# A change to a kernel

A Trainium2 kernel in raw Bass. Each change is traced through the code before it is run; then its result is given, and at the end why.

## The inputs

From the reference program:

~~~python
kernel_name = 'mk_vit_tower_d1_tok_img768_r4_4915f4'
~~~

The reference program's inputs, by name, type and shape:

~~~text
x: float32 [4, 3, 64, 64]
L0_tok_W0: float32 [64, 48]
L0_tok_b0: float32 [64]
L0_tok_W1: float32 [64, 192]
L0_tok_b1: float32 [64]
L0_tok_W2: float32 [64, 768]
L0_tok_b2: float32 [64]
L0_tok_Wf: float32 [192, 192]
L0_tok_bf: float32 [192]
L0_tok_idx0: int32 [4096]
L0_tok_idx1: int32 [1024]
L0_tok_idx2: int32 [256]
L0_attn_W_qkv: float32 [2304, 192]
L0_attn_W_out: float32 [192, 768]
L0_ffn_Wr: float32 [192, 8]
L0_ffn_w1: float32 [8, 192, 768]
L0_ffn_w3: float32 [8, 192, 768]
L0_ffn_w2: float32 [8, 768, 192]
L0_ffn_s1: float32 [192, 768]
L0_ffn_s3: float32 [192, 768]
L0_ffn_s2: float32 [768, 192]
~~~

## The kernel

This version passes the check below. Parts that the changes do not touch are left out, as marked.

~~~python
from contextlib import ExitStack
import numpy as np
import concourse.bass as bass
from concourse import mybir
ALU = mybir.AluOpType
ACT = mybir.ActivationFunctionType
AX = mybir.AxisListType
F32 = mybir.dt.float32
F32R = mybir.dt.float32r
I32 = mybir.dt.int32
BF16 = mybir.dt.bfloat16
P = 128
B = 4
CH = 3
GP = 16
EMB = 64
N1, C1 = 1024, 12
N2, C2 = 256, 48
X12 = 8 * B * C1 + 2 * B * C2
TOK = 256
N = B * TOK
NT = N // P
D = 192
KC = 2
TAIL = D - P
DW = P + 2 * TAIL
PLANES = 3
HEADS = 12
DH = 64
INNER = HEADS * DH
PAIRS = HEADS // 2
AHEAD = PAIRS // 2
LOGIT_GAIN = 8.0
EXPERTS = 8
FF = 768
FM = FF // P
CAP = 320
CT = (P, P, CAP - 2 * P)
SLOTS = EXPERTS * CAP
DROPPED = 8192.0
SHARED_CHUNK = 512
EW = 32 + EXPERTS
RSQRT_START = float(0x5F3759DF)
RW = DW + 2
INIT_ROWS = 5
TRASH = N
LN_EPS = 1e-5
W13 = 2 * FF
def vit_tower(nc, ins, out):
    with ExitStack() as ctx:
        def sem(name):
            return ctx.enter_context(nc.semaphore(name))
        def sb(name, shape, dt=F32, where=ctx):
            return where.enter_context(nc.sbuf_tensor(name, shape, dt))
        slots_in = nc.dram_tensor("slots_in", [SLOTS, RW], F32, kind="Internal").ap()
        bank = ctx.enter_context(nc.psum_tensor("bank", [P, 8, 512], F32))
        ident = sb("ident", [P, P])
# ... lines 58 to 65 left out
        w2e = sb("w2e", [P, 2, FM, D])
# ... lines 67 to 141 left out
        sc_t = sb("sc_t", [P, N], F32R, ranking)
# ... lines 143 to 145 left out
        he = sb("he", [P, FM, CAP], F32, late)
        xd = sb("xd", [P, 2, 3, RW], F32, late)
        wn = sb("wn", [P, 2, 3, 2], F32, late)
        xd_hi = sb("xd_hi", [P, KC, CAP], F32R, late)
        xd_lo = sb("xd_lo", [P, KC, CAP], F32R, late)
        ye = sb("ye", [P, 2, 3, D], F32, late)
# ... lines 152 to 170 left out
        added = [sem("added_0"), sem("added_1")]
# ... lines 172 to 206 left out
        pool_hi = sem("pool_hi")
        pool_lo = sem("pool_lo")
        reg_waited = sem("reg_waited")
        raw_split = sem("raw_split")
        xn2_ready = sem("xn2_ready")
        xs1_ready = sem("xs1_ready")
        x2t_done = sem("x2t_done")
        x2_hi_ready = sem("x2_hi_ready")
        x2_lo_ready = sem("x2_lo_ready")
        wr_split = sem("wr_split")
        logits_done = sem("logits_done")
        lsh_ready = sem("lsh_ready")
        ex_ready = sem("ex_ready")
        topk_ready = sem("topk_ready")
        late_zeroed = sem("late_zeroed")
        sct_done = sem("sct_done")
        sct_copied = sem("sct_copied")
        sc_lo_ready = sem("sc_lo_ready")
        rank_rows = sem("rank_rows")
        rank_read = sem("rank_read")
        noh_ready = sem("noh_ready")
        wins_counted = sem("wins_counted")
        count_read = sem("count_read")
        slot_ready = sem("slot_ready")
        gu_done = sem("gu_done")
        gate_ready = sem("gate_ready")
        hid_ready = sem("hid_ready")
        xdt_done = sem("xdt_done")
        xd_hi_ready = sem("xd_hi_ready")
        xd_lo_ready = sem("xd_lo_ready")
        ye_done = sem("ye_done")
        ye_copied = sem("ye_copied")
        ys_done = sem("ys_done")
        ys_read = sem("ys_read")
        onehot = we[:].rearrange("p a c n -> p (a c n)")
        wq_raw = (w2e[:].rearrange("p a m d -> p (a m d)"), wq_rest[:])
        STEPS = ["t2", "o2", "i2_0", "i2_1", "t1", "o1", "t0_0", "a_0", "t0_1a", "a_1a", "t0_1b", "a_1b"]
        STEP = {s: i + 1 for i, s in enumerate(STEPS)}
        FUSED_AT = (((2, 0), (2, 1), (3, 0), (3, 1)), ((6, 0), (1, 0), (3, 0), (3, 1)))
        HI_PIECES, LO_PIECES = 4, 3
        NPRE, NGAP = 4, 5
        X2_BANK = (6, 7, 6, 1)
        MSTEPS = [(c, m) for c in range(N // SHARED_CHUNK) for m in range(FM)]
        GROUPS = ((0, 1), (2, 3), (4,), (5,), (6,), (7,))
        COUNT_BANK = (None, 7, 7, 7, 7, 0, 2, 0)
        OUT_BANK = (6, 4, 5, 7)
        def gate_bank(n):
            if n < NGAP:
                return 4 + 2 * (n % 2)
            return 4 + 2 * (n - NGAP) % 3
        def up_bank(n):
            if n < NGAP:
                return 5 + 2 * (n % 2)
            return 4 + (2 * (n - NGAP) + 1) % 3
        block = ctx.enter_context(nc.Block(no_gpsimd_drain=True))
        @block.sync
        def _(sp):
            sp.dma_start(idx0[:], ins["idx0"]).then_inc(idx_in, 16)
# ... lines 265 to 278 left out
            def load_slots(e, par):
                full = slots_in[bass.ds(e * CAP, 2 * P), :].rearrange("(t p) d -> p t d", p=P)
                sp.dma_start(xd[:, par, 0:2, :], full).then_inc(xd_in[par], 16)
                sp.dma_start(xd[0:CT[2], par, 2, :], slots_in[bass.ds(e * CAP + 2 * P, CT[2]), :]).then_inc(xd_in[par], 16)
            def load_up(e, par):
                sp.wait_ge(raw_split, e + 2)
                sp.dma_start(raw[:, 1 - par], ins["w13"][bass.ds(e + 2, 1)].rearrange("o p c -> (o p) c")).then_inc(raw_in[1 - par], 16)
            def load_down(e, par):
                sp.wait_ge(ye_done, 3 * e + 3)
                sp.dma_start(w2e[:, par], ins["w2"][bass.ds(e + 2, 1)].rearrange("o p m d -> (o p) m d")).then_inc(w2e_in[par], 16)
            load_slots(0, 0)
            load_slots(1, 1)
# ... lines 291 to 309 left out
        def _(pool):
            nc.gpsimd.memset(empty[:], 0.0).then_inc(empty_ready, 1)
            pool.wait_ge(idx_in, 16)
            for half in range(2):
                for g in range(GP):
# ... lines 315 to 317 left out
            def hi_piece(n, dst, q):
                w = KC * W13 // HI_PIECES
                cols = slice(q * w, (q + 1) * w)
                x = nc.gpsimd.tensor_scalar(dst[:, 0:2].rearrange("p c n -> p (c n)")[:, cols], raw[:, n % 2, cols], 1.0, 0.0, ALU.mult, ALU.add)
                if q == HI_PIECES - 1:
                    x.then_inc(pool_hi, 1)
            def lo_piece(n, dst, q):
                w = W13 // LO_PIECES
                cols = slice(q * w, (q + 1) * w)
                if q == 0:
                    pool.wait_ge(pool_hi, n + 1)
                x = nc.gpsimd.tensor_tensor(dst[:, 2, cols], raw[:, n % 2, cols], dst[:, 0, cols].bitcast(F32), ALU.subtract)
                if q == LO_PIECES - 1:
                    x.then_inc(pool_lo, 1)
            def tail_piece(n, dst, q):
                w = W13 // LO_PIECES
                cols = slice(q * w, (q + 1) * w)
                if q == 0:
                    pool.wait_ge(pool_lo, n + 1)
                x = nc.gpsimd.tensor_tensor(dst[TAIL:P, 1, cols], raw[TAIL:P, n % 2, W13 + q * w:W13 + (q + 1) * w],
                                            dst[TAIL:P, 1, cols].bitcast(F32), ALU.subtract)
                if q == LO_PIECES - 1:
                    x.then_inc(raw_split, 1)
            def split_between(n, dst, first, dma):
                for q in range(HI_PIECES + 2 * LO_PIECES):
                    pool.wait_ge(norm_done, first + q)
                    if q < HI_PIECES:
                        hi_piece(n, dst, q)
                    elif q < HI_PIECES + LO_PIECES:
                        lo_piece(n, dst, q - HI_PIECES)
                    else:
                        tail_piece(n, dst, q - HI_PIECES - LO_PIECES)
                    if dma is not None:
                        load_piece(q)
            pool.wait_ge(xn_ready, 1)
            pool.wait_ge(first_raw_in[0], 16)
            for q in range(HI_PIECES):
                hi_piece(0, ws[:], q)
            for q in range(LO_PIECES):
                lo_piece(0, ws[:], q)
            for q in range(LO_PIECES):
                tail_piece(0, ws[:], q)
            pool.wait_ge(raw_split, 1)
            pool.wait_ge(picked, 3)
            pieces = [(raw[:, 0, q * W13 // 2:(q + 1) * W13 // 2], ins["w13"][1][:, q * W13 // 2:(q + 1) * W13 // 2], second_raw_in)
                      for q in range(2 * KC)]
# ... lines 364 to 368 left out
            def load_piece(i):
                dst, src, landed = pieces[i]
                nc.gpsimd.dma_start(dst, src).then_inc(landed, 16)
            pool.wait_ge(empty_ready, 2)
            pool.wait_ge(first_raw_in[1], 16)
            split_between(1, we[:, 0], HEADS, True)
            pool.wait_ge(raw_split, 2)
            assert len(pieces) == HI_PIECES + 2 * LO_PIECES
            for e in range(2):
                nc.gpsimd.dma_start(w2e[:, e], ins["w2"][e]).then_inc(first_w2e_in, 16)
            pool.wait_ge(second_raw_in, 16 * 2 * KC)
            split_between(2, we[:, 1], 2 * HEADS, None)
            pool.wait_ge(raw_split, 3)
            pool.wait_ge(xn2_ready, NT)
            nc.gpsimd.memset(oh[:], 0.0).then_inc(late_zeroed, 1)
            nc.gpsimd.memset(score[:], 0.0).then_inc(late_zeroed, 1)
            nc.gpsimd.memset(sc_t[:].bitcast(F32), 0.0).then_inc(late_zeroed, 1)
            nc.gpsimd.memset(oh_t[:].bitcast(F32), 0.0).then_inc(late_zeroed, 1)
            pool.wait_ge(slots_empty, 16 * SLOTS // (P * INIT_ROWS))
            pool.wait_ge(xs1_ready, 1)
            for i, tiles in enumerate(GROUPS):
                pool.wait_ge(slot_ready, i + 1)
                for t in tiles:
                    for k in range(2):
                        nc.gpsimd.indirect_dma_start(out=slots_in, out_offset=bass.IndirectOffsetOnAxis(ap=slot[:, k, t:t + 1], axis=0),
                                                     in_=xs[:, k, t, :], in_offset=None, bounds_check=SLOTS - 1,
                                                     oob_is_err=False).then_inc(scattered, 16)
            def add_rows(e, par, before=None):
                if before is not None:
                    pool.wait_ge(added[1 - par], before)
                for s, rows in enumerate(CT):
                    pool.wait_ge(ye_copied, 3 * e + s + 1)
                    pool.sem_inc(reg_waited, 1)
                    nc.gpsimd.indirect_dma_start(out=out, out_offset=bass.IndirectOffsetOnAxis(ap=wn[0:rows, par, s, 1:2].bitcast(I32), axis=0),
                                                 in_=ye[0:rows, par, s, :], in_offset=None,
                                                 compute_op=ALU.add).then_inc(added[par], 16)
            def next_hi(e, par, landed):
                pool.wait_ge(raw_in[1 - par], 16 * landed)
                pool.wait_ge(gu_done, len(MSTEPS) + FM * e + FM)
                pool.sem_inc(reg_waited, 1)
                nc.gpsimd.tensor_scalar(we[:, par, 0:2].rearrange("p c n -> p (c n)"), raw[:, 1 - par], 1.0, 0.0, ALU.mult, ALU.add).then_inc(pool_hi, 1)
            next_hi(0, 0, 1)
            pool.wait_ge(trash_zeroed, 16)
            pool.wait_ge(out_base, 16 * NT)
            add_rows(0, 0)
            next_hi(1, 1, 1)
            add_rows(1, 1, 48)
# ... lines 416 to 421 left out
            add_rows(EXPERTS - 1, 1, 48 * EXPERTS // 2)
            pool.wait_ge(added[1], 48 * EXPERTS // 2)
        @block.tensor
        def _(pe):
            mm = nc.tensor.matmul
            def product(dst, w, x_hi, x_lo):
                mm(dst, w[:, 2], x_hi[:, 0], start=True, stop=False)
                mm(dst, w[:, 0], x_lo[:, 0], start=False, stop=False)
                mm(dst, w[:, 1], x_lo[:, 1], start=False, stop=False)
                mm(dst, w[:, 1], x_hi[:, 1], start=False, stop=False)
                return mm(dst, w[:, 0], x_hi[:, 0], start=False, stop=True)
            def product_by_token(dst, x_hi, x_lo, w):
                mm(dst, x_hi[:, 0], w[:, 2], start=True, stop=False)
                mm(dst, x_lo[:, 0], w[:, 0], start=False, stop=False)
                mm(dst, x_lo[:, 1], w[:, 1], start=False, stop=False)
                mm(dst, x_hi[:, 1], w[:, 1], start=False, stop=False)
                return mm(dst, x_hi[:, 0], w[:, 0], start=False, stop=True)
# ... lines 439 to 463 left out
            for half in range(2):
                mm(bank[0:EMB, 6 + half, :], o2s[:], i2m[:, half], start=True, stop=True).then_inc(pe_tok, 1)
            pe.wait_ge(picks, 2)
            for half in range(2):
# ... lines 468 to 491 left out
            def turn_half(half, first, end):
                for b in range(first, end):
                    t = nc.tensor.transpose(bank[0:GP * CH, half, b * P:(b + 1) * P], s0[:, half, b], ident[:])
                t.then_inc(pe_tok, 1)
            def level_0(half, first, end, turned_half):
                pe.wait_ge(tok_copied, STEP[turned_half])
                mm(bank[0:EMB, 4 + half, first * P:end * P], w0t[:], x0t[:, half, first:end].rearrange("p b t -> p (b t)"),
                   start=True, stop=True).then_inc(pe_tok, 1)
            def fuse(half, images):
                for b in images:
                    bk, place = FUSED_AT[half][b]
                    dst = bank[:, bk, place * D:(place + 1) * D]
                    mm(dst, cat_a[:, half, b], wft[:, 0], start=True, stop=False)
                    t = mm(dst, cat_b[:, half, b], wft[0:EMB + 1, 1], start=False, stop=True)
                t.then_inc(fused, 1)
# ... lines 507 to 519 left out
            def turn_x(b):
                pe.wait_ge(xn_ready, b + 1)
                for c in range(KC):
                    for half in range(2):
                        t = nc.tensor.transpose(bank[:, 6, c * TOK + half * P:c * TOK + (half + 1) * P],
                                                xn[:, half, c * P:(c + 1) * P], ident[:])
                t.then_inc(xt_done, 1)
            def project(col):
                product(bank[:, 4, 0:TOK], wq[:, :, col:col + P], xt_hi, xt_lo).then_inc(proj_done, 1)
            def project_q(b, p, first=False):
                if not first:
                    pe.wait_ge(k_ready, PAIRS * b + p)
                if p == 0:
                    pe.wait_ge(xt_lo_ready, b + 1)
                project(p * P)
            def project_k(b, p):
                pe.wait_ge(q_ready, PAIRS * b + p + 1)
                project(INNER + p * P)
            def project_v(side, sh, bk):
                cols = slice(2 * INNER + side * (INNER // 2), 2 * INNER + (side + 1) * (INNER // 2))
                rows = slice(sh * P, (sh + 1) * P)
                product_by_token(bank[:, bk, 0:INNER // 2], xt_hi[:, :, rows], xt_lo[:, :, rows], wq[:, :, cols]).then_inc(vproj_done, 1)
# ... lines 542 to 556 left out
            def turn_probs(b, hd):
                u = HEADS * b + hd
                pe.wait_ge(norm_done, u + 1)
                if hd:
                    pe.wait_ge(pt_ready, u)
                for sh in range(2):
                    for half in range(2):
                        t = nc.tensor.transpose(bank[:, 3, sh * TOK + half * P:sh * TOK + (half + 1) * P],
                                                prob[:, hd % 3, half, sh * P:(sh + 1) * P], ident[:])
                t.then_inc(pt_done, 1)
# ... lines 567 to 581 left out
            def project_out(b, half, bk):
                pe.wait_ge(o_ready, PAIRS * b + PAIRS)
                project_out_part(half, bk, range(PAIRS)).then_inc(oproj_done, 1)
# ... lines 585 to 651 left out
            def project_out_part(half, bk, pairs):
                for p in pairs:
                    t = mm(bank[:, bk, 0:D], ot[:, p, half * P:(half + 1) * P], wo[:, p], start=(p == 0), stop=(p == PAIRS - 1))
                return t
            def turn_x2(q):
                pe.wait_ge(xn2_ready, 2 * q + 2)
                if q == 0:
                    pe.wait_ge(v_ready, 4 * B)
                if q == 2:
                    pe.wait_ge(x2_lo_ready, 1)
                for c in range(KC):
                    for i in range(2):
                        t = nc.tensor.transpose(bank[:, X2_BANK[q], c * TOK + i * P:c * TOK + (i + 1) * P],
                                                xs[:, 0, 2 * q + i, c * P:(c + 1) * P], ident[:])
                t.then_inc(x2t_done, 1)
# ... lines 667 to 671 left out
            def logits(tiles):
                for t in tiles:
                    rows = slice(t * P, (t + 1) * P)
                    x = product_by_token(bank[:, 0, t * EXPERTS:(t + 1) * EXPERTS], x2_hi[:, :, rows], x2_lo[:, :, rows], wr)
                return x
            def hidden(n, weights, m, x_hi, x_lo, cols, w):
                pair = 4 + 2 * (m % 2)
                if not (isinstance(n, int) and n < 2):
                    pe.wait_ge(hid_ready, n - 1)
                for half in range(2):
                    at = half * FF + m * P
                    t = product(bank[:, pair + half, 0:w], weights[:, :, at:at + P], x_hi[:, :, cols], x_lo[:, :, cols])
                t.then_inc(gu_done, 1)
# ... lines 685 to 702 left out
            def shared_hidden(n):
                shared_part(n, 0)
                shared_part(n, 1)
# ... lines 706 to 732 left out
            x.then_inc(sct_done, 1)
            def shared_out(t, bk):
                for m in range(FM):
                    x = mm(bank[:, bk, 0:D], hs[:, m, t * P:(t + 1) * P], w2s[:, m], start=(m == 0), stop=(m == FM - 1))
                x.then_inc(ys_done, 1)
            pe.wait_ge(late_zeroed, 4)
            pe.wait_ge(w2s_in, 16)
            pe.wait_ge(noh_ready, 1)
            def count_wins(j, sources):
                for i in sources:
                    t, k = divmod(i, 2)
                    at = (j - t) * P
                    x = mm(bank[:, COUNT_BANK[j], j * EXPERTS:(j + 1) * EXPERTS], wins[t][k][:, at:at + P], noh[:, k, t],
                           start=(i == 0), stop=(i == 2 * j - 1))
                return x
            def shared_tile(t):
                if t < 3:
                    pe.wait_ge(hid_ready, len(MSTEPS) - 1 + min(t, 1))
                elif t == 3:
                    pe.wait_ge(count_read, 3)
                else:
                    pe.wait_ge(ys_read, t - 3)
                shared_out(t, OUT_BANK[t % 4])
            n = NGAP
            for i in range(2 * NT):
# ... lines 758 to 772 left out
                if k == 1 and t:
                    if t == 2:
                        pe.wait_ge(count_read, 1)
                    if t == 4:
                        pe.wait_ge(count_read, 2)
                    count_wins(t, range(2 * t - 1 if t > 4 else 0, 2 * t)).then_inc(wins_counted, 1)
                if n < len(MSTEPS):
                    shared_part(n, k)
                    n += k
                else:
                    shared_tile(k)
            assert n == len(MSTEPS)
            for t in range(2, NT - 2):
                shared_tile(t)
            def turn_slots(e, par, first=False):
                if not first:
                    pe.wait_ge(xd_lo_ready, e)
                pe.wait_ge(xd_in[par], 32 * (e // 2 + 1) if isinstance(e, int) else 32 * (e_pair[0] + 1))
                for c in range(KC):
                    for s, rows in enumerate(CT):
                        t = nc.tensor.transpose(bank[:, c, s * P:s * P + rows], xd[0:rows, par, s, c * P:(c + 1) * P],
                                                ident[0:rows, 0:rows])
                t.then_inc(xdt_done, 1)
            e_pair = [0]
            def expert(e, par, last):
                pe.wait_ge(xd_lo_ready, e + 1)
                pe.wait_ge(raw_split, e + 2)
                for m in range(FM):
                    hidden(len(MSTEPS) + FM * e + m, we[:, par], m, xd_hi, xd_lo, slice(0, CAP), CAP)
                if not last:
                    if par == 1:
                        e_pair[0] = e_pair[0] + 1
                    turn_slots(e + 1, 1 - par)
                if isinstance(e, int) and e < 2:
                    pe.wait_ge(first_w2e_in, 32)
                else:
                    pe.wait_ge(w2e_in[par], 16 * e_pair_now[0])
                pe.wait_ge(hid_ready, len(MSTEPS) + FM * e + FM)
                for s, rows in enumerate(CT):
                    if not (isinstance(e, int) and 3 * e + s < 2):
                        pe.wait_ge(ye_copied, 3 * e + s - 1)
                    for m in range(FM):
                        t = mm(bank[0:rows, 2 + (3 * par + s) % 2, 0:D], he[:, m, s * P:s * P + rows], w2e[:, par, m],
                               start=(m == 0), stop=(m == FM - 1))
                    t.then_inc(ye_done, 1)
            turn_slots(0, 0, first=True)
            for t in range(NT - 2, NT):
                shared_tile(t)
            pe.wait_ge(ys_read, NT)
            e_pair_now = [0]
            expert(0, 0, False)
            expert(1, 1, False)
            with pe.Fori(1, EXPERTS // 2 - 1) as ee:
                e_pair[0] = ee
                e_pair_now[0] = ee
                expert(2 * ee, 0, False)
                expert(2 * ee + 1, 1, False)
            e_pair[0] = e_pair_now[0] = EXPERTS // 2 - 1
            expert(EXPERTS - 2, 0, False)
            expert(EXPERTS - 1, 1, True)
        @block.scalar
        def _(sc):
            fn = nc.scalar.activation
            def copied(step, *ops):
                sc.wait_ge(pe_tok, STEP[step])
                for x in ops:
                    last = x()
                last.then_inc(tok_copied, 1)
            def grouped_rows(dst, src, g):
                return fn(dst.rearrange("p b (g c) -> p g b c", g=g), src.rearrange("p (g b c) -> p g b c", g=g, b=dst.shape[1]), ACT.Copy)
            sc.wait_ge(picked, 1)
            fn(x2p[:].rearrange("p q n -> p (q n)"), bank[0:2 * C2, 6, :], ACT.Copy).then_inc(picked_copied, 1)
            sc.wait_ge(turned, 1)
            for q in range(2):
# ... lines 847 to 855 left out
            for c in range(KC):
                fn(wq[:, c], wq_raw[c], ACT.Copy).then_inc(wq_hi_ready, 1)
            for half in range(2):
                sc.wait_ge(picked, 2 + half)
                fn(x1p[:, half * 512:(half + 1) * 512], bank[0:B * C1, 4 + half, :], ACT.Copy).then_inc(picked_copied, 1)
            sc.wait_ge(turned, 2)
            grouped_rows(s1g[:], bank[:, 0, 0:8 * B * C1], 8).then_inc(grouped, 1)
            copied("t1", lambda: fn(x1t[:].rearrange("p c b t -> p b c t"), bank[0:96, 1, :].rearrange("p (b c t) -> p b c t", b=B, c=2), ACT.Copy))
            copied("o1", lambda: fn(o1s[:].rearrange("p q e -> p (q e)"), bank[:, 3, 0:2 * EMB], ACT.Copy))
            def copy_half(step, half, first, end):
                copied(step, lambda: fn(x0t[:, half, first:end].rearrange("p b t -> p (b t)"), bank[0:GP * CH, half, first * P:end * P], ACT.Copy))
            def copy_level_0(step, half, first, end):
                copied(step, lambda: fn(cat_a[:, half, first:end].rearrange("p b t -> p (b t)"), bank[:, 4 + half, first * P:end * P],
                                        ACT.Identity, bias=bcat[:, 0:1]))
            def copy_h(n, half, b, images):
                bk, place = FUSED_AT[half][b]
                sc.wait_ge(fused, n)
                fn(h[:].rearrange("p (b i) d -> p i b d", i=2)[:, half, b:b + images],
                   bank[:, bk, place * D:(place + images) * D].rearrange("p (b d) -> p b d", b=images), ACT.Copy).then_inc(h_in, 1)
            copy_half("t0_0", 0, 0, B)
            copy_level_0("a_0", 0, 0, B)
# ... lines 877 to 883 left out
            def copy_x(b):
                sc.wait_ge(xt_done, b + 1)
                fn(xt_hi[:].rearrange("p c t -> p (c t)"), bank[:, 6, :], ACT.Copy).then_inc(xt_hi_ready, 1)
            def hi_part(b, p, n, dst, scale, done):
                sc.wait_ge(proj_done, HEADS * b + n)
                if not (isinstance(b, int) and b == 0 and p < AHEAD):
                    for side in range(2):
                        sc.wait_ge(scores_done[side], PAIRS * b + p - AHEAD + 1)
                fn(dst, bank[:, 4, 0:TOK], ACT.Copy, scale=scale).then_inc(done, 1)
            def copy_q(b, p):
                hi_part(b, p, 2 * p + 1, qs[:, p % AHEAD, 0], LOGIT_GAIN, q_hi_ready)
            def copy_k(b, p):
                hi_part(b, p, 2 * p + 2, ks[:, p % AHEAD, 0], 1.0, k_hi_ready)
            def copy_v(n, side, sh, bk):
                sc.wait_ge(vproj_done, n)
                fn(v[:, sh, side * (INNER // 2):(side + 1) * (INNER // 2)], bank[:, bk, 0:INNER // 2], ACT.Copy).then_inc(v_ready, 1)
            def exps(b, hd):
                sc.wait_ge(max_ready, HEADS * b + hd + 1)
                at = hd % 3
                for half in range(2):
                    last = fn(prob[:, at, half], bank[:, at, half * TOK:(half + 1) * TOK], ACT.Exp,
                              bias=negmax[:, at, half:half + 1], accum_out=rowsum[:, at, half:half + 1])
                last.then_inc(exp_done, 1)
            def copy_probs(b, hd):
                u = HEADS * b + hd
                sc.wait_ge(pt_done, u + 1)
                if hd >= 4:
                    sc.wait_ge(pv_done, u - 2 - hd % 2)
                fn(prob_t[:, hd % 4].rearrange("p s t -> p (s t)"), bank[:, 3, :], ACT.Copy).then_inc(pt_ready, 1)
            def copy_o(b, p):
                sc.wait_ge(pv_done, HEADS * b + 2 * p + 2)
                fn(ot[:, p], bank[:, 5, 0:TOK], ACT.Copy).then_inc(o_ready, 1)
            copy_x(0)
            copy_h(4, 1, 1, 1)
# ... lines 918 to 964 left out
            def copy_x2(q):
                sc.wait_ge(x2t_done, q + 1)
                fn(x2_hi[:, :, q * TOK:(q + 1) * TOK], bank[:, X2_BANK[q], :].rearrange("p (c t) -> p c t", c=KC), ACT.Copy).then_inc(x2_hi_ready, 1)
            with sc.Fori(0, B - 1) as b:
                image(b, False)
            image(B - 1, True)
            def silu(n, m, w):
                sc.wait_ge(gu_done, n + 1)
                if not (isinstance(n, int) and n < 2):
                    sc.wait_ge(hid_ready, n - 1)
                bk = gate_bank(n) if isinstance(n, int) and n < len(MSTEPS) else 4 + 2 * (m % 2)
                fn(gate[:, m % 2, 0:w], bank[:, bk, 0:w], ACT.Silu).then_inc(gate_ready, 1)
            silu(0, MSTEPS[0][1], SHARED_CHUNK)
            copy_x2(3)
            sc.wait_ge(lsh_ready, 1)
            fn(big[1][:], big[0][:], ACT.Exp).then_inc(ex_ready, 1)
            for n in range(1, NPRE):
                silu(n, MSTEPS[n][1], SHARED_CHUNK)
            sc.wait_ge(late_zeroed, 4)
            sc.wait_ge(sct_done, 1)
            fn(sc_t[0:EW], bank[0:EW, 0:2, :].rearrange("p a c -> p (a c)"), ACT.Copy).then_inc(sct_copied, 1)
            sc.wait_ge(sct_done, 2)
            fn(oh_t[0:EW, 0], bank[0:EW, 2:4, :].rearrange("p a c -> p (a c)"), ACT.Copy).then_inc(sct_copied, 1)
            fn(noh[:], oh[:, :, :, 0:EXPERTS], ACT.Copy, scale=-1.0).then_inc(noh_ready, 1)
            sc.wait_ge(sct_done, 3)
            fn(oh_t[0:EW, 1], bank[0:EW, 0:2, :].rearrange("p a c -> p (a c)"), ACT.Copy).then_inc(sct_copied, 1)
            sc.wait_ge(xn2_ready, NT)
            fn(xs[:, 1, :, 0:DW], xs[:, 0, :, 0:DW], ACT.Copy).then_inc(xs1_ready, 1)
            for n in range(NPRE, len(MSTEPS)):
                silu(n, MSTEPS[n][1], SHARED_CHUNK)
            def split_slots(e):
                sc.wait_ge(xdt_done, e + 1)
                fn(xd_hi[:], bank[:, 0:KC, 0:CAP], ACT.Copy).then_inc(xd_hi_ready, 1)
            def copy_out(e, par, stored=None):
                if stored is not None:
                    sc.wait_ge(added[par], stored)
                for s, rows in enumerate(CT):
                    sc.wait_ge(ye_done, 3 * e + s + 1)
                    fn(ye[0:rows, par, s], bank[0:rows, 2 + (3 * par + s) % 2, 0:D], ACT.Copy,
                       scale=wn[0:rows, par, s, 0:1]).then_inc(ye_copied, 1)
            def expert(e, par, last, stored=None):
                for m in range(FM):
                    silu(len(MSTEPS) + FM * e + m, m, CAP)
                if not last:
                    split_slots(e + 1)
                copy_out(e, par, stored)
            split_slots(0)
            expert(0, 0, False)
            expert(1, 1, False)
            with sc.Fori(1, EXPERTS // 2 - 1) as ee:
                expert(2 * ee, 0, False, 48 * ee)
                expert(2 * ee + 1, 1, False, 48 * ee)
            expert(EXPERTS - 2, 0, False, 48 * (EXPERTS // 2 - 1))
            expert(EXPERTS - 1, 1, True, 48 * (EXPERTS // 2 - 1))
        @block.vector
        def _(vec):
# ... lines 1021 to 1024 left out
            def step(x):
                x.then_inc(dve, 1)
                steps[0] += 1
                vec.wait_ge(dve, offset[0] + steps[0])
# ... lines 1029 to 1040 left out
            def split_lo(src, dst, cols, signal):
                tt(dst[:, 2, cols], src[:, 0, cols], dst[:, 0, cols].bitcast(F32), ALU.subtract)
                tt(dst[TAIL:P, 1, cols], src[TAIL:P, 1, cols], dst[TAIL:P, 1, cols].bitcast(F32), ALU.subtract).then_inc(signal, 1)
# ... lines 1044 to 1051 left out
            def split_wq(side):
                half = slice(side * (INNER // 2), (side + 1) * (INNER // 2))
                def cols(x):
                    return x.rearrange("p (j n) -> p j n", j=3)[:, :, half]
                tt(cols(wq[:, 2]), cols(wq_raw[0]), cols(wq[:, 0].bitcast(F32)), ALU.subtract)
                tt(cols(wq[TAIL:P, 1]), cols(wq_raw[1][TAIL:P]), cols(wq[TAIL:P, 1].bitcast(F32)), ALU.subtract).then_inc(wq_split, 1)
            def regroup(half):
                vec.wait_ge(g0_in[half], 16 * GP)
                nc.vector.tensor_copy(s0[:, half].rearrange("p b (g c) -> p b g c", g=GP),
                                      g0[:, half].rearrange("p g (b c) -> p b g c", b=B)).then_inc(grouped_0, 1)
            def inv_std(m, a, n):
                cols = slice(a, a + n)
                var, y, t, half_v = ve[:, cols], rstd[:, cols], nt1[:, cols], hv[:, cols]
                newton = [lambda: tt(t, y, y, ALU.mult), lambda: tt(t, t, half_v, ALU.mult), lambda: stt(y, t, 1.5, y, ALU.add, ALU.mult)]
                return [lambda: ts(var, m[:, cols, 1], LN_EPS, None, ALU.add),
                        lambda: ts(y.bitcast(I32), var.bitcast(I32), 1, None, ALU.arith_shift_right),
                        lambda: ts(y.bitcast(I32), y.bitcast(I32), -1.0, RSQRT_START, ALU.mult, ALU.add),
                        lambda: ts(half_v, var, -0.5, None, ALU.mult)] + 3 * newton
            def moments_of(t):
                return [lambda: nc.vector.bn_stats(stats[:, t], h[:, t]),
                        lambda: nc.vector.bn_aggr(mv[:, t], stats[:, t])]
            def aggregate(t):
                return lambda: nc.vector.bn_aggr(mv2[:, t], stats2[:, t])
            def settle():
                vec.wait_ge(dve, offset[0] + steps[0])
            def tick(n=1):
                for _ in range(n):
                    if chain:
                        settle()
                        chain.pop(0)().then_inc(dve, 1)
                        steps[0] += 1
            def run(fs):
                for f in fs:
                    step(f())
# ... lines 1086 to 1094 left out
            def normalize(b):
                for half in range(2):
                    t = 2 * b + half
                    m = mv[:, bass.ds(t, 1), 0]
                    r = rstd[:, bass.ds(t, 1)]
                    for to, cols in ((slice(0, D), slice(0, D)), (slice(D, DW), slice(P, D))):
                        x = ts(xn[:, half, to], h[:, bass.ds(t, 1), cols].rearrange("p o d -> p (o d)"), m, r, ALU.subtract, ALU.mult)
                x.then_inc(xn_ready, 1)
            def rest_x(b):
                vec.wait_ge(xt_hi_ready, b + 1)
                tt(xt_lo[:].rearrange("p c t -> p (c t)"), bank[:, 6, :], xt_hi[:].rearrange("p c t -> p (c t)").bitcast(F32),
                   ALU.subtract).then_inc(xt_lo_ready, 1)
            def rest_q(b, p):
                at = p % AHEAD
                vec.wait_ge(q_hi_ready, PAIRS * b + p + 1)
                stt(qs[:, at, 1], bank[:, 4, 0:TOK], LOGIT_GAIN, qs[:, at, 0].bitcast(F32), ALU.mult, ALU.subtract).then_inc(q_ready, 1)
            def rest_k(b, p):
                at = p % AHEAD
                vec.wait_ge(k_hi_ready, PAIRS * b + p + 1)
                tt(ks[:, at, 1], bank[:, 4, 0:TOK], ks[:, at, 0].bitcast(F32), ALU.subtract).then_inc(k_ready, 1)
            def head_max(b, hd):
                vec.wait_ge(scores_done[hd % 2], PAIRS * b + hd // 2 + 1)
                nc.vector.tensor_reduce(negmax[:, hd % 3], bank[:, hd % 3, :].rearrange("p (h s) -> p h s", h=2), AX.X, ALU.max,
                                        negate=True).then_inc(max_ready, 1)
            def head_norm(b, hd):
                vec.wait_ge(exp_done, HEADS * b + hd + 1)
                at = hd % 3
                step(nc.vector.reciprocal(rinv[:, at], rowsum[:, at]))
                for half in range(2):
                    x = ts(prob[:, at, half], prob[:, at, half], rinv[:, at, half:half + 1], None, ALU.mult)
                x.then_inc(norm_done, 1)
# ... lines 1126 to 1138 left out
            head_norm(0, 1)
            def add_heads(b, half, bk):
                vec.wait_ge(oproj_done, 2 * b + half + 1)
                ht = h[:, bass.ds(2 * b + half, 1)].rearrange("p o d -> p (o d)")
                st = stats2[:, bass.ds(2 * b + half, 1)].rearrange("p o d -> p (o d)")
                tt(ht, bank[:, bk, 0:D], ht, ALU.add).then_inc(resid_done, 1)
                vec.wait_ge(resid_done, 2 * b + half + 1)
                step(nc.vector.bn_stats(st, ht))
# ... lines 1147 to 1202 left out
            def normalize_2(t):
                ts(xs[:, 0, t, 0:D], h[:, t], mv2[:, t, 0:1], rstd[:, t:t + 1], ALU.subtract, ALU.mult)
                ts(xs[:, 0, t, D:DW], h[:, t, P:D], mv2[:, t, 0:1], rstd[:, t:t + 1], ALU.subtract, ALU.mult).then_inc(xn2_ready, 1)
            def rest_x2(q):
                vec.wait_ge(x2_hi_ready, q + 1)
                cols = slice(q * TOK, (q + 1) * TOK)
                tt(x2_lo[:, :, cols], bank[:, X2_BANK[q], :].rearrange("p (c t) -> p c t", c=KC), x2_hi[:, :, cols].bitcast(F32),
                   ALU.subtract).then_inc(x2_lo_ready, 1)
# ... lines 1211 to 1224 left out
            def wide(x):
                return x.unsqueeze(2).to_broadcast([P, NT, EXPERTS])
            def mul_hidden(n, m, dst, w):
                vec.wait_ge(gate_ready, n + 1)
                bk = up_bank(n) if isinstance(n, int) and n < len(MSTEPS) else 5 + 2 * (m % 2)
                tt(dst, gate[:, m % 2, 0:w], bank[:, bk, 0:w], ALU.mult).then_inc(hid_ready, 1)
            done = [0]
            def shared_mul():
                n = done[0]
                if n < len(MSTEPS):
                    c, m = MSTEPS[n]
                    mul_hidden(n, m, hs[:, m, c * SHARED_CHUNK:(c + 1) * SHARED_CHUNK], SHARED_CHUNK)
                    done[0] += 1
# ... lines 1238 to 1257 left out
            def choose(k, vals, top, idx):
                step(nc.vector.tensor_reduce(top, vals, AX.X, ALU.max))
                step(tt(key, vals, wide(top), ALU.is_lt))
                step(stt(key, key, float(EXPERTS), iota8[:], ALU.mult, ALU.add))
                step(nc.vector.tensor_reduce(idx, key, AX.X, ALU.min))
                tt(oh[:, k, :, 32:EW], iota8[:], wide(idx), ALU.is_equal)
                step(tt(chosen[k], iota8[:], wide(idx), ALU.is_equal))
            vec.wait_ge(late_zeroed, 2)
            choose(0, pr, p1, i1)
            shared_mul()
# ... lines 1268 to 1286 left out
            tt(sc_t[32:EW], bank[32:EW, 0:2, :].rearrange("p a c -> p (a c)"), sc_t[32:EW].bitcast(F32),
               ALU.subtract).then_inc(sc_lo_ready, 1)
            def add_shared(t, bk):
                vec.wait_ge(ys_done, t + 1)
                tt(h[:, t], bank[:, bk, 0:D], h[:, t], ALU.add).then_inc(ys_read, 1)
            def find_slots(g, tiles):
                a, b = tiles[0], tiles[-1] + 1
                if b > 1:
# ... lines 1295 to 1297 left out
                    tt(rk[:, c:b, :, 0:EXPERTS], oh[:, :, c:b, 0:EXPERTS].rearrange("p k t e -> p t k e"),
                       ahead.unsqueeze(2).to_broadcast([P, b - c, 2, EXPERTS]), ALU.mult).then_inc(count_read, 1)
                    vec.wait_ge(count_read, g + 1)
                vec.wait_ge(rank_read, 2 * b)
                to = (slice(None), slice(None), slice(a, b))
                step(nc.vector.tensor_reduce(rank[to].rearrange("p k t -> p t k"), rk[:, a:b], AX.X, ALU.add, negate=True))
                ts(drop[to], rank[to], float(CAP), DROPPED, ALU.is_ge, ALU.mult).then_inc(dve, 1)
                steps[0] += 1
                step(tt(rank[to], rank[to], base[to], ALU.add))
# ... lines 1307 to 1322 left out
            for t in range(NT - 2):
                add_shared(t, OUT_BANK[t % 4])
            def rest_slots(e, par, added_before=None):
                vec.wait_ge(xd_hi_ready, e + 1)
                if added_before is not None:
                    vec.wait_ge(added[par], added_before)
                nc.vector.tensor_copy(wn[:, par, 0:2], xd[:, par, 0:2, DW:RW])
                nc.vector.tensor_copy(wn[0:CT[2], par, 2], xd[0:CT[2], par, 2, DW:RW])
                tt(xd_lo[:], bank[:, 0:KC, 0:CAP], xd_hi[:].bitcast(F32), ALU.subtract).then_inc(xd_lo_ready, 1)
            def next_lo(e, par, m):
                w = W13 // (FM // 2)
                cols = slice(m // 2 * w, (m // 2 + 1) * w)
                src, dst = raw[:, par].rearrange("p (c n) -> p c n", c=KC), we[:, 1 - par]
                if m == 0:
                    vec.wait_ge(pool_hi, e + 3)
                if m % 2 == 0:
                    tt(dst[:, 2, cols], src[:, 0, cols], dst[:, 0, cols].bitcast(F32), ALU.subtract)
                else:
                    x = tt(dst[TAIL:P, 1, cols], src[TAIL:P, 1, cols], dst[TAIL:P, 1, cols].bitcast(F32), ALU.subtract)
                    if m == FM - 1:
                        x.then_inc(raw_split, 1)
            def expert(e, par, added_before=None, splits=True):
                if not (isinstance(e, int) and e == 0):
                    vec.wait_ge(ye_done, 3 * e)
                for m in range(FM):
                    mul_hidden(len(MSTEPS) + FM * e + m, m, he[:, m], CAP)
                    if splits:
                        next_lo(e, par, m)
                if not (isinstance(e, int) and e == EXPERTS - 1):
                    rest_slots(e + 1, 1 - par, added_before)
            rest_slots(0, 0)
            for t in range(NT - 2, NT):
                add_shared(t, OUT_BANK[t % 4])
            expert(0, 0, splits=False)
            expert(1, 1, 48)
            with vec.Fori(1, EXPERTS // 2 - 1) as ee:
                expert(2 * ee, 0, 48 * ee)
                expert(2 * ee + 1, 1, 48 * (ee + 1))
            expert(EXPERTS - 2, 0, 48 * (EXPERTS // 2 - 1))
            expert(EXPERTS - 1, 1, splits=False)
def _interp(n_in, n_out):
    pos = (np.arange(n_out, dtype=np.float32) + np.float32(0.5)) * np.float32(n_in / n_out) - np.float32(0.5)
    pos = np.clip(pos, 0.0, n_in - 1).astype(np.float32)
    i0 = np.floor(pos).astype(np.int64)
    i1 = np.minimum(i0 + 1, n_in - 1)
    w = (pos - i0).astype(np.float32)
    m = np.zeros((n_in, n_out), np.float32)
    m[i0, np.arange(n_out)] += np.float32(1.0) - w
    m[i1, np.arange(n_out)] += w
    return m
def _layout(x, W0, b0, W1, b1, W2, b2, Wf, bf, idx0, idx1, idx2, Wqkv, Wout, Wr, w1, w3, w2, s1, s3, s2):
    def patches(p):
        n = 64 // p
        return x.reshape(B, CH, n, p, n, p).transpose(2, 4, 0, 3, 5, 1).reshape(n * n, B * p * p * CH)
    a = {"x0": patches(1)}
# ... lines 1378 to 1403 left out
    rows = np.arange(P * INIT_ROWS).reshape(P, INIT_ROWS)
# ... lines 1405 to 1409 left out
    def chunks(w):
        tail = np.concatenate([w[..., P:, :], w[..., P:, :]], -2)
        return np.stack([w[..., 0:P, :], tail], -2)
# ... lines 1413 to 1420 left out
def kernel(x, L0_tok_W0, L0_tok_b0, L0_tok_W1, L0_tok_b1, L0_tok_W2, L0_tok_b2, L0_tok_Wf, L0_tok_bf,
# ... lines 1422 to 1430 left out
    ins = {k: nc.dram_tensor(f"in_{k}", a.shape, mybir.dt.from_np(a.dtype), kind="ExternalInput").ap() for k, a in arrays.items()}
    out = nc.dram_tensor("out_tokens", (N + CAP, D), F32, kind="ExternalOutput").ap()
# ... lines 1433 to 1436 left out
~~~

## The check

Each version is built for the chip and then run in the instruction-level simulator with its race detector on. The run must end, and the outputs must be finite and agree with the reference within bounds. A version can fail by a data race, a semaphore race, a deadlock, NaN or inf, wrong values, a read of memory that it has not written, or a refusal by the build. The simulator fills memory that was never written with NaN and refuses most reads of bytes that still belong to an earlier tile.

## Change 1, to the kernel above

~~~diff
--- before.py
+++ after.py
@@ -219,6 +219,7 @@
         ex_ready = sem("ex_ready")
         topk_ready = sem("topk_ready")
         late_zeroed = sem("late_zeroed")
+        xd_padded = sem("xd_padded")
         sct_done = sem("sct_done")
         sct_copied = sem("sct_copied")
         sc_lo_ready = sem("sc_lo_ready")
@@ -236,6 +237,7 @@
         xd_lo_ready = sem("xd_lo_ready")
         ye_done = sem("ye_done")
         ye_copied = sem("ye_copied")
+        ye_half_copied = sem("ye_half_copied")
         ys_done = sem("ys_done")
         ys_read = sem("ys_read")
         onehot = we[:].rearrange("p a c n -> p (a c n)")
@@ -246,6 +248,7 @@
         HI_PIECES, LO_PIECES = 4, 3
         NPRE, NGAP = 4, 5
         X2_BANK = (6, 7, 6, 1)
+        YE_ORDER = (2, 0, 1)
         MSTEPS = [(c, m) for c in range(N // SHARED_CHUNK) for m in range(FM)]
         GROUPS = ((0, 1), (2, 3), (4,), (5,), (6,), (7,))
         COUNT_BANK = (None, 7, 7, 7, 7, 0, 2, 0)
@@ -384,6 +387,8 @@
             nc.gpsimd.memset(score[:], 0.0).then_inc(late_zeroed, 1)
             nc.gpsimd.memset(sc_t[:].bitcast(F32), 0.0).then_inc(late_zeroed, 1)
             nc.gpsimd.memset(oh_t[:].bitcast(F32), 0.0).then_inc(late_zeroed, 1)
+            pool.wait_ge(late_zeroed, 4)
+            nc.gpsimd.memset(xd[CT[2]:P, :, 2, :], 0.0).then_inc(xd_padded, 1)
             pool.wait_ge(slots_empty, 16 * SLOTS // (P * INIT_ROWS))
             pool.wait_ge(xs1_ready, 1)
             for i, tiles in enumerate(GROUPS):
@@ -396,8 +401,11 @@
             def add_rows(e, par, before=None):
                 if before is not None:
                     pool.wait_ge(added[1 - par], before)
-                for s, rows in enumerate(CT):
-                    pool.wait_ge(ye_copied, 3 * e + s + 1)
+                for i, s in enumerate(YE_ORDER):
+                    rows = CT[s]
+                    pool.wait_ge(ye_copied, 3 * e + i + 1)
+                    if rows < P:
+                        pool.wait_ge(ye_half_copied, e + 1)
                     pool.sem_inc(reg_waited, 1)
                     nc.gpsimd.indirect_dma_start(out=out, out_offset=bass.IndirectOffsetOnAxis(ap=wn[0:rows, par, s, 1:2].bitcast(I32), axis=0),
                                                  in_=ye[0:rows, par, s, :], in_offset=None,
@@ -789,9 +797,8 @@
                     pe.wait_ge(xd_lo_ready, e)
                 pe.wait_ge(xd_in[par], 32 * (e // 2 + 1) if isinstance(e, int) else 32 * (e_pair[0] + 1))
                 for c in range(KC):
-                    for s, rows in enumerate(CT):
-                        t = nc.tensor.transpose(bank[:, c, s * P:s * P + rows], xd[0:rows, par, s, c * P:(c + 1) * P],
-                                                ident[0:rows, 0:rows])
+                    for s in range(len(CT)):
+                        t = nc.tensor.transpose(bank[:, c, s * P:(s + 1) * P], xd[:, par, s, c * P:(c + 1) * P], ident[:])
                 t.then_inc(xdt_done, 1)
             e_pair = [0]
             def expert(e, par, last):
@@ -808,13 +815,24 @@
                 else:
                     pe.wait_ge(w2e_in[par], 16 * e_pair_now[0])
                 pe.wait_ge(hid_ready, len(MSTEPS) + FM * e + FM)
-                for s, rows in enumerate(CT):
-                    if not (isinstance(e, int) and 3 * e + s < 2):
-                        pe.wait_ge(ye_copied, 3 * e + s - 1)
+                for i, s in enumerate(YE_ORDER):
+                    rows = CT[s]
+                    if not (isinstance(e, int) and 3 * e + i < 2):
+                        pe.wait_ge(ye_copied, 3 * e + i - 1)
+                    if i == 2:
+                        pe.wait_ge(ye_half_copied, e + 1)
+                    bk = 2 + (3 * par + i) % 2
                     for m in range(FM):
-                        t = mm(bank[0:rows, 2 + (3 * par + s) % 2, 0:D], he[:, m, s * P:s * P + rows], w2e[:, par, m],
-                               start=(m == 0), stop=(m == FM - 1))
+                        if rows == P:
+                            t = mm(bank[:, bk, 0:D], he[:, m, s * P:(s + 1) * P], w2e[:, par, m],
+                                   start=(m == 0), stop=(m == FM - 1))
+                        else:
+                            for half in range(2):
+                                t = mm(bank[half * rows:(half + 1) * rows, bk, 0:D // 2], he[:, m, s * P:s * P + rows],
+                                       w2e[:, par, m, half * (D // 2):(half + 1) * (D // 2)],
+                                       start=(m == 0), stop=(m == FM - 1))
                     t.then_inc(ye_done, 1)
+            pe.wait_ge(xd_padded, 1)
             turn_slots(0, 0, first=True)
             for t in range(NT - 2, NT):
                 shared_tile(t)
@@ -998,9 +1016,11 @@
             def copy_out(e, par, stored=None):
                 if stored is not None:
                     sc.wait_ge(added[par], stored)
-                for s, rows in enumerate(CT):
-                    sc.wait_ge(ye_done, 3 * e + s + 1)
-                    fn(ye[0:rows, par, s], bank[0:rows, 2 + (3 * par + s) % 2, 0:D], ACT.Copy,
+                for i, s in enumerate(YE_ORDER):
+                    rows = CT[s]
+                    sc.wait_ge(ye_done, 3 * e + i + 1)
+                    cols = D if rows == P else D // 2
+                    fn(ye[0:rows, par, s, 0:cols], bank[0:rows, 2 + (3 * par + i) % 2, 0:cols], ACT.Copy,
                        scale=wn[0:rows, par, s, 0:1]).then_inc(ye_copied, 1)
             def expert(e, par, last, stored=None):
                 for m in range(FM):
@@ -1341,7 +1361,13 @@
                     x = tt(dst[TAIL:P, 1, cols], src[TAIL:P, 1, cols], dst[TAIL:P, 1, cols].bitcast(F32), ALU.subtract)
                     if m == FM - 1:
                         x.then_inc(raw_split, 1)
-            def expert(e, par, added_before=None, splits=True):
+            def other_half(e, par, stored):
+                if stored is not None:
+                    vec.wait_ge(added[par], stored)
+                vec.wait_ge(ye_done, 3 * e + 1)
+                ts(ye[0:CT[2], par, 2, D // 2:D], bank[CT[2]:2 * CT[2], 2 + (3 * par) % 2, 0:D // 2], wn[0:CT[2], par, 2, 0:1], None,
+                   ALU.mult).then_inc(ye_half_copied, 1)
+            def expert(e, par, added_before=None, splits=True, stored=None):
                 if not (isinstance(e, int) and e == 0):
                     vec.wait_ge(ye_done, 3 * e)
                 for m in range(FM):
@@ -1350,16 +1376,17 @@
                         next_lo(e, par, m)
                 if not (isinstance(e, int) and e == EXPERTS - 1):
                     rest_slots(e + 1, 1 - par, added_before)
+                other_half(e, par, stored)
             rest_slots(0, 0)
             for t in range(NT - 2, NT):
                 add_shared(t, OUT_BANK[t % 4])
             expert(0, 0, splits=False)
             expert(1, 1, 48)
             with vec.Fori(1, EXPERTS // 2 - 1) as ee:
-                expert(2 * ee, 0, 48 * ee)
-                expert(2 * ee + 1, 1, 48 * (ee + 1))
-            expert(EXPERTS - 2, 0, 48 * (EXPERTS // 2 - 1))
-            expert(EXPERTS - 1, 1, splits=False)
+                expert(2 * ee, 0, 48 * ee, stored=48 * ee)
+                expert(2 * ee + 1, 1, 48 * (ee + 1), stored=48 * ee)
+            expert(EXPERTS - 2, 0, 48 * (EXPERTS // 2 - 1), stored=48 * (EXPERTS // 2 - 1))
+            expert(EXPERTS - 1, 1, splits=False, stored=48 * (EXPERTS // 2 - 1))
 def _interp(n_in, n_out):
     pos = (np.arange(n_out, dtype=np.float32) + np.float32(0.5)) * np.float32(n_in / n_out) - np.float32(0.5)
     pos = np.clip(pos, 0.0, n_in - 1).astype(np.float32)
~~~

### Trace

1. Hunks in order.
- New semaphores `xd_padded` and `ye_half_copied`, and the constant `YE_ORDER = (2, 0, 1)`.
- Pool: a wait on `late_zeroed` 4, then a zero memset of `xd[64:128, :, 2, :]`.
- `add_rows`: new order of s, with an extra wait for the 64-row tile.
- `turn_slots`: every transpose is now 128 by 128.
- PE `expert`: new order; the 64-row tile becomes two column halves on PSUM partitions 0:64 and 64:128 of one bank.
- PE: a wait on `xd_padded` before the first `turn_slots`.
- ScalarE `copy_out`: new order, 96 columns for tile 2.
- VectorE: `other_half` writes `ye[0:64, par, 2, 96:192]`, with new `stored` arguments.

2. Padding. `CT = (128, 128, 64)` and RW = 258. The memset covers partitions 64 to 127 of both parities. `load_slots` writes `xd[0:CT[2], par, 2, :]`, partitions 0 to 63, so no reload touches the padding. As far as the reloads go, the single memset therefore serves all eight experts. `pe.wait_ge(xd_padded, 1)` stands before the first transpose, so NaN cannot enter from those rows.

3. Could the early memset hit bytes still in use under another name? `xd` is allocated in `late` and `sc_t` in `ranking`; lines 143 to 145 and the stack closings are left out. Formerly `xd` was first written by `load_slots`, in the SP stream; now Pool writes it right after the fourth `late_zeroed` memset, while ranking continues. The printed lines show no sharing between the two stacks, and the memset follows `pool.wait_ge(xn2_ready, NT)`, after the attention work. The wait on `late_zeroed` 4 also orders it after the four memsets. No overlap can be established; this stays a residual risk.

4. Transposes. For s = 2 the output is `bank[:, c, 256:384]`, inside the 512 columns of bank c. Input and identity are both 128 partitions. `split_slots` and `rest_slots` read only `0:CAP` = 0:320, so columns 320 to 383 stay unread. Reuse of banks 0 and 1 is still guarded by `xd_lo_ready` e, met after VectorE's last read. Closed.

5. Split matmul. For i = 0, s = 2, lhsT is `he[:, m, 256:320]`, 64 columns; the rhs is 96 columns of `w2e`. Outputs start at partitions 0 and 64. Does `start=True` for the second half clear the first half's accumulation? On the Trainium skill's PSUM page the cleared zero region is the bank times the quadrants written. Partitions 0:64 are quadrants 0 and 1, and 64:128 are quadrants 2 and 3, so the interleaved groups are independent. The same row range feeds both, so these are column tiles, not different row tiles. `ye_done` sits on the last matmul (m = 5, half 1), and matmuls complete in program order.

6. Bank turnover. Let n = 3e + i; the bank is 2 + n % 2, since par equals e mod 2.
- e = 0: i = 0 uses bank 2, i = 1 bank 3, i = 2 bank 2. The last waits for `ye_copied` 1 and `ye_half_copied` 1, covering both readers of bank 2.
- e = 1: i = 0 uses bank 3 and waits for `ye_copied` 2, the copy of n = 1. Its i = 1 uses bank 2 and waits for 3; its i = 2 uses bank 3 and waits for 4 and for half count 2.
- e = 7: i = 2 waits for 22 and half count 8, which is again both readers of n = 21.
No PE write can overtake a reader.

7. ScalarE reads partitions 0:64 of the half tile while VectorE may read 64:128 of the same bank. Is that a collision? The PSUM page measures different quadrants of one bank as clean. The destinations, columns 0:96 and 96:192 of `ye`, are disjoint bytes.

8. Operands of `other_half`. A VectorE read of PSUM from partition 64 writes SBUF from partition 0; both are quadrant starts. There is one PSUM tensor input, and the pointer scalar `wn[0:64, par, 2, 0:1]` is its only SBUF input, so the two-SBUF-input hazard does not arise. The output is fp32. The half products land on rows 0 to 63 in order, and `wn` row r scales row r. The values are right.

9. Is `wn` settled before `other_half`? `rest_slots(e)` copies it earlier on the same queue, and its final subtract increments `xd_lo_ready`. PE waits on `xd_lo_ready` e + 1 before the expert, and `other_half` waits on `ye_done` 3e + 1, which closes the read-after-write. `rest_slots(e+1)` in between writes the other parity. The next overwrite of the same parity waits on `added`, which follows the DMAs that followed `ye_half_copied`.

10. Reuse of `ye`. For e = 2 and 3, `stored` is 48; for 4 and 5, 96; for 6 and 7, 144. Each is exactly three DMAs per earlier expert of that parity. e = 0 and 1 need none. `add_rows` waits for `ye_copied` 3e + 1 and `ye_half_copied` e + 1 before sending tile 2, then 3e + 2 and 3e + 3 for tiles 0 and 1. Both halves are complete before the accumulate reads them.

11. Can the new wait close a cycle? PE at i = 2 of expert e needs `other_half(e)`, which stands behind `rest_slots(e+1)`. That needs `xd_hi_ready` e + 2, from ScalarE's `split_slots(e+1)`, placed before `copy_out(e)`. It in turn needs `xdt_done`, which PE gives in `turn_slots(e+1)`, ahead of its output matmuls. `rest_slots` also waits on `added` for expert e - 1: expert 1 waits for 48 on parity 0, expert 3 for 96. Those DMAs need expert e - 1's copies, already ahead in each stream. VectorE and PE both move on. Expert 7 skips `rest_slots` and goes straight to `other_half`.

12. Remaining counts. `load_down` still waits for `ye_done` 3e + 3, and VectorE's `ye_done` 3e still means every read of `he` is over. Three increments per expert remain, on one engine each; the new semaphores have one incrementing engine each. Pool's wait on its own four memsets cannot block.

13. Weighing. No certain fault was found. The riskiest new access is the early zeroing of `xd`, ordered toward its reader by `pe.wait_ge(xd_padded, 1)`, though the left-out allocation cannot be checked. Next is the VectorE read of the upper half bank, closed by `pe.wait_ge(ye_half_copied, e + 1)`. The forecast is a pass, with a data race through shared storage as the remaining possibility.

Verdict before the run: it passes the check (chance of passing: 71 in 100).

### Result

The version failed with a data race.

~~~text
RaceCondition: Single-core race (core 0)
READ(sc_t) without proper synchronization with prior op WRITE(xd) which is Pool instruction #85, but this READ is only synchronized with Pool instructions through #84.
Prior Instruction I-371 :  PL Memset wait:S[late_zeroed]>=4 out=[dt.float32@xd_set+99588:[[1548, 64], [774, 2], [1, 258]]] mode=Const constant=0  update:S[xd_padded]++1
Current Instruction I-1899 :  PE Matmult wait:S[sct_copied]>=2 out=[dt.float32@bank_set+1024:[[4096, 128], [1, 512]]] in=[dt.float32r@sc_t_set:[[1024, 128], [1, 512]], dt.float32r@oh_t_set:[[2048, 128], [1, 128]]] start_tensor_calc=True stop_tensor_calc=True tile_size=(128, 128) tile_position=(0, 0) 
~~~

## Trying a fix

The message sets PE instruction I-1899, which reads `sc_t` and `oh_t` for the ranking, against Pool's memset I-371 of `xd[CT[2]:P, :, 2, :]`. The two tensors therefore share bytes. The memset waits only for `late_zeroed` 4; the read is ordered behind Pool #84, not #85, so zeros may land before it. Step 3 left this open as a risk and its appeal to the attention work misses the ranking, which comes later. The memset line's place set the fault off. Holding PE back would invite the zeros into live scores; the write must instead follow the last ranking access. The parent's `load_slots` already writes `xd` safely, likely behind left-out SP waits. Pool can inherit that order by waiting for `xd_in[1]` to reach 32, just before `next_hi(0, 0, 1)`.

~~~diff
--- before.py
+++ after.py
@@ -388,6 +388,4 @@
             nc.gpsimd.memset(sc_t[:].bitcast(F32), 0.0).then_inc(late_zeroed, 1)
             nc.gpsimd.memset(oh_t[:].bitcast(F32), 0.0).then_inc(late_zeroed, 1)
-            pool.wait_ge(late_zeroed, 4)
-            nc.gpsimd.memset(xd[CT[2]:P, :, 2, :], 0.0).then_inc(xd_padded, 1)
             pool.wait_ge(slots_empty, 16 * SLOTS // (P * INIT_ROWS))
             pool.wait_ge(xs1_ready, 1)
@@ -416,4 +414,6 @@
                 pool.sem_inc(reg_waited, 1)
                 nc.gpsimd.tensor_scalar(we[:, par, 0:2].rearrange("p c n -> p (c n)"), raw[:, 1 - par], 1.0, 0.0, ALU.mult, ALU.add).then_inc(pool_hi, 1)
+            pool.wait_ge(xd_in[1], 32)
+            nc.gpsimd.memset(xd[CT[2]:P, :, 2, :], 0.0).then_inc(xd_padded, 1)
             next_hi(0, 0, 1)
             pool.wait_ge(trash_zeroed, 16)
~~~

Both loads of parity 1 have landed at 32, so the memset inherits SP's order after the ranking. It touches partitions 64 to 127 only, disjoint from the tile-2 loads. No cycle appears: the scatters precede the wait, and PE needs `xd_padded` before the expert matmuls that `next_hi` awaits. Parity 1 reloads should follow PE's read. The risks are left-out SP waits and a hidden objection to the two engines reading one output bank. Chance of passing: 80 in 100.

The patched version passed the check.

The run confirms that the later memset leaves no reported race and that no deadlock or second fault shows; the patched version was not run on a chip. The patch cures by ordering. It orders more than the bytes need: the zeroing also waits for two loads of other bytes. The try's "live scores" does not fit `sc_t`: the printed writes put its scores on partitions 0 to 39, and the memset writes partitions 64 to 127.

## Why change 1 failed

The deciding rule, from the message, is that two accesses to overlapping bytes, of which at least one is a write, need an ordering even when the code gives the bytes two names. `xd` is allocated in `late`, and `sc_t` in `ranking`. `pe.wait_ge(xd_padded, 1)` stands before `turn_slots`, after the ranking matmuls in PE's order, so it cannot hold the zeroing back from them.

Before the change, the first printed write of `xd` was the load in `load_slots`. It fetches what the scatters store, and the last of those follow `slot_ready` 6. For the last group `find_slots` waits for `rank_read` 2 * 8 = 16, so the ranking reads should come first. The increments of `rank_read` and `slot_ready`, parts of `find_slots` and the SP waits are left out, so this chain is likely, not fully printed.

For the named pair a chip would probably read the same value: printed writers after the zeroing touch only `sc_t[0:EW]`, EW = 40, while the memset puts zeros on partitions 64 to 127. Whether `xd` overlaps other ranking buffers is not printed, so harm on a chip stays unclear (not run).

The trace in hindsight. Step 3 asked the right question and left it as a residual risk: "No overlap can be established". It leaned toward separate storage because no printed line showed sharing, and took `xn2_ready` NT as protection. The printed uses of `sc_t` begin after that wait.

The printed code gave the warning: `sb` takes a `where` stack, `sc_t` goes to `ranking` and the next printed buffers to `late`, a separate scope from `ctx`. Separate scopes are there so that storage can be reused. The change made the first write of `xd` much earlier than the load of scattered rows; the patched version puts the zeroing behind that load again.

Step 13 rightly said that `pe.wait_ge(xd_padded, 1)` orders the zeroing toward its reader, but offered nothing else for that access; the wait orders the new reader of `xd`, never the old readers of the bytes. It did name shared storage as the remaining risk. The matmul and semaphore counts of steps 5 to 12 hold on recount.

To carry over. When a change writes a buffer of a later allocation scope earlier than before, check that write against the last reads and writes of any earlier buffers whose storage it may reuse, not only against the new buffer's own readers.
